# A change to a kernel

A Trainium2 kernel in raw Bass. Each change is traced through the code before it is run; then its result is given, and at the end why.

## The inputs

From the reference program:

~~~python
kernel_name = 'mk_xattn_ffn_d1_seqx_r4_b34ea5'
~~~

The reference program's inputs, by name, type and shape:

~~~text
x: float32 [8, 256, 256]
ctx_1024: float32 [8, 77, 256]
L0_xattn_ln_gamma: float32 [256]
L0_xattn_ln_beta: float32 [256]
L0_xattn_w_q: float32 [256, 1024]
L0_xattn_w_kv: float32 [256, 2048]
L0_xattn_w_out: float32 [1024, 256]
L0_xattn_b_out: float32 [256]
L0_xattn_gate: float32 [1]
L0_ffn_w_gate: int32 [768, 256]
L0_ffn_w_up: int32 [768, 256]
L0_ffn_w_down: int32 [256, 768]
~~~

## The kernel

This version passes the check below. Parts that the changes do not touch are left out, as marked.

~~~python
from contextlib import ExitStack
import concourse.bass as bass
from concourse import mybir
F32 = mybir.dt.float32
F32R = mybir.dt.float32r
I32 = mybir.dt.int32
ACT = mybir.ActivationFunctionType
ALU = mybir.AluOpType
AXIS_X = mybir.AxisListType.X
P = 128
BANK = 512
HEADS = 16
EPS = 1e-5
RSQRT_SEED = 0x5F3759DF
HOISTED = 2
MISC_BANKS = (6, 7, 3)
SCORE_BANKS = (0, 1, 2)
LAST_BANKS = (0, 1, 2, 4, 5, 6)
PE_ORDER = "T0 S2 T1 X1T S3 V0 XT G0 G1 G2 T2 G3 S0 T3 G4 G5 V1 S1 O0 O1 D0 D1".split()
DVE_ORDER = "LN1 M2 LN Z2 X1 M3 O0 H0 Z3 H1 H2 M0 H3 H4 O1 Z0 H5 M1 R0 Z1 R1 AG Y0 Y1".split()
ACT_ORDER = "Ta C0 C1 E2 X1 O0 X WO t0 t1 E3 t2 h0 C2 Tb t3 h1 C3 h2 t4 E0 h3 O1 h4 t5 h5 E1".split()
POOL_ORDER = "P2 Ta X h0 P3 B WO h1 h2 h3 h4 Tb P0 h5 P1 XS2".split()
SP_ORDER = "RES V LN OUT".split()
PE_START = "v0 XT v1 v2 v3 S0 v4 FL S1 v5 v6 v7 v8 v9".split()
ACT_START = "Ta X v0 v1 v2 v3 Tb v4 E0 v5 TG E1 v6 v7 v8 v9".split()
DVE_START = "LN B0 B1 B2 BC M0 BR s4 M1 Z0 Z1 s5 s6 s7 BI".split()
POOL_START = "XS F0 F1 F2 Ta X Tb P0 P1".split()
ACT_TS = "1 3 5 6 8 10 12 13 15".split()
STATS_AFTER = "k2 w0 w1 k3 k4 w2 t2 t3".split()
V_BANKS = (4, 5, None, 2, 3, 4, 5, None, 4, 5)
FIRST_X = 4
CTX_FIRST = 3
WARM_UP = (8, 2, 8, 2)
EXACT = 4096.0
QUANT = 1.0 / 127.0
def xattn_ffn_kernel(nc, x, ctx_in, ln_gamma, ln_beta, w_q, w_kv, w_out, b_out, gate,
                     w_gate, w_up, w_down, out):
    B, S, D = x.shape
    K = ctx_in.shape[1]
    INNER = w_q.shape[1]
    DH = INNER // HEADS
    HID = w_gate.shape[0]
    DC = D // P
    NT = S // P
    IC = INNER // P
    FC = HID // P
    HK = HEADS * K
    HG = HEADS // 2
    HB = HG // 2
    CR = B * K
    RC = (CR + P - 1) // P
    HALF = B // 2
    HC = HALF * K
    SCALE = DH ** -0.5
    NU = 2 * NT
    GK = HG * K
    BK = HB * K
    Q = NT * P
    WP = 4
    WK_AT = (0, 1, 2, 4, 6, IC)
    VS = 4
    LN_STEPS = 2 + 9
    X_STEPS = 4 + 12
# ... lines 64 to 67 left out
    v_scratch = nc.dram_tensor("v_scratch", (CR, INNER), F32, kind="Internal").ap()
    whole, weights_in, parts_in, before_loop = ExitStack(), ExitStack(), ExitStack(), ExitStack()
    with whole:
        def sem(name):
            return whole.enter_context(nc.semaphore(name))
        def sb(name, shape, dt=F32, where=whole):
            return where.enter_context(nc.sbuf_tensor(name, shape, dt))
# ... lines 75 to 78 left out
        ident = sb("ident", [P, P])
# ... lines 80 to 102 left out
        wg = sb("wg", [P, DC, HID], F32R)
        wu = sb("wu", [P, DC, HID], F32R)
        wd = sb("wd", [P, FC, D], F32R)
# ... lines 106 to 140 left out
        h_hi = sb("h_hi", [P, FC, Q], F32R)
        h_lo = sb("h_lo", [P, FC, Q], F32R)
        x1_hat = sb("x1_hat", [P, NT, D])
        x2_hi = sb("x2_hi", [P, DC, Q], F32R)
        x2_lo = sb("x2_lo", [P, DC, Q], F32R)
# ... lines 146 to 148 left out
        stream = sb("stream", [P, 2, NT, D])
        tanh_g = sb("tanh_g", [P, 2, Q])
        hid = sb("hid", [P, 2, Q])
        stats = sb("stats", [P, NT, 6])
        mv = sb("mv", [P, NT, 2])
        var_eps = sb("var_eps", [P, NT])
        rstd = sb("rstd", [P, NT])
        tmp = sb("tmp", [P, NT])
        spare = sb("spare", [P, 1])
        ps = whole.enter_context(nc.psum_tensor("ps", [P, 8, BANK], F32))
# ... lines 159 to 170 left out
        s_float = [sem(f"{n}_made_float") for n in ("wg", "wu", "wd")]
        s_large = [sem(f"largest_of_{n}") for n in ("wg", "wu", "wd")]
        s_row, s_rows = sem("largest_of_a_partition"), sem("largest_of_partitions_transposed")
        s_flag = sem("inexact_flag_step")
        s_wf = [sem(f"{n}_in_place") for n in ("wg", "wu", "wd")]
# ... lines 176 to 179 left out
        xt_done, x2t_done, gu_done = sem("xt_done"), sem("x2t_done"), sem("gu_done")
        down_done, proj_done = sem("down_done"), sem("proj_done")
        max_done, sub_done, sum_done, rec_done = sem("max_done"), sem("sub_done"), sem("sum_done"), sem("rec_done")
        olo_done, x2lo_done, gated, hid_done = sem("olo_done"), sem("x2lo_done"), sem("gated"), sem("hid_done")
        x1_done, stat_done, ln_step, x1hat_done = sem("x1_done"), sem("stat_done"), sem("ln_step"), sem("x1hat_done")
        aggr_done, spare_cleared = sem("aggr_done"), sem("spare_cleared")
        consts_set = sem("consts_set")
        xhat_done, y_done = sem("xhat_done"), sem("y_done")
        exp_done, pt_copied, ohi_done = sem("exp_done"), sem("pt_copied"), sem("ohi_done")
        thi_done, tanh_done, hhi_done = sem("thi_done"), sem("tanh_done"), sem("hhi_done")
        x2hi_done, xn_done, xnhi_done = sem("x2hi_done"), sem("xn_done"), sem("xnhi_done")
        probs_done, tlo_done, hlo_done = sem("probs_done"), sem("tlo_done"), sem("hlo_done")
        xres_biased, xnlo_done = sem("xres_biased"), sem("xnlo_done")
        shared = [n for n in PE_ORDER if n in ("X1T", "XT", "G0", "G1", "G2", "G3", "G4", "G5", "D0", "D1", "O0", "O1")]
        bank = {n: MISC_BANKS[i % len(MISC_BANKS)] for i, n in enumerate(shared)}
# ... lines 195 to 213 left out
        def wait(eng, s, value):
            if isinstance(value, int) and value <= 0:
                return
            eng.wait_ge(s, value)
# ... lines 218 to 246 left out
        def job_of(token):
            if token[0] == "v":
                return first_v + int(token[1:])
# ... lines 250 to 257 left out
        holder, before = {}, []
# ... lines 259 to 261 left out
        def evacuated(eng, n):
            if n in by_act:
                eng.wait_ge(s_act, by_act[n])
            if n in by_dve:
                eng.wait_ge(s_dve, by_dve[n])
        turn_parity = [0]
        def residual_of(b, ago=0):
            return stream[:, (turn_parity[0] + ago) % 2]
        def x_room(b):
            return x_ln[:] if b == 0 else x_rooms[:, (b - 1) % 4 * NT:((b - 1) % 4 + 1) * NT, :]
        def score_bank(b, u, r):
            return SCORE_BANKS[(2 * NU * b + 2 * u + r) % len(SCORE_BANKS)]
        def last(b):
            return isinstance(b, int) and b == B
        def hid_of(b, f):
            return t_all[:, 0, f, 0:Q] if last(b) else hid[:, f % 2, :]
        def tanh_of(b, f):
            return t_all[:, 1, f, 0:Q] if last(b) else tanh_g[:, f % 2, :]
        def gate_up_psum(b, f):
            return ps[:, LAST_BANKS[f], :] if last(b) else ps[:, bank[f"G{f}"], :]
        def rows(r):
            return min(P, CR - r * P)
        def psum_of(n):
            j, b = jobs[n], banks_of(n)[0]
            if j[0] == "ctx":
                return ps[:, b, 0:DC * P].rearrange("p (c r) -> p c r", c=DC)[:, :, 0:rows(j[1])]
            if j[0] == "v":
                return ps[0:rows(j[1]), b, :]
            if j[0] == "k":
                return ps[:, b:b + 2, 0:HC]
            if j[0] == "t":
                return ps[:, b:b + 2, 0:HC].rearrange("p e (b k) -> p e b k", k=K)
            return ps[:, b, :].rearrange("p (c r) -> p c r", c=2)
        def v_slot(r):
            return r if r < VS else VS - 2
# ... lines 297 to 308 left out
        def parts(n):
            j = jobs[n]
            if j[0] == "ctx":
                cols = slice(j[1] * P, j[1] * P + rows(j[1]))
                return [(psum_of(n), ct_hi[:, :, cols], ct_lo[:, :, cols])]
            if j[0] == "k":
                return [(psum_of(n), kt_hi[:, j[1], :].rearrange("p (n c) -> p n c", n=2),
                         kt_lo[:, j[1], :].rearrange("p (n c) -> p n c", n=2))]
            pairs = slice(2 * j[1], 2 * j[1] + 2)
            return [(psum_of(n), wqt_hi[:, pairs, :], wqt_lo[:, pairs, :])]
        def rsqrt(step, r, v, half, tmp):
            tt = nc.gpsimd.tensor_tensor
            n = v.shape[1]
            step(tt(half, v, consts[:, 1, 0:n], ALU.mult))
            step(nc.gpsimd.tensor_scalar(r.bitcast(I32), v.bitcast(I32), -0.5, RSQRT_SEED, ALU.mult, ALU.add))
            for _ in range(3):
                step(tt(tmp, r, r, ALU.mult))
                step(tt(tmp, tmp, half, ALU.mult))
                step(tt(tmp, tmp, consts[:, 2, 0:n], ALU.add))
                step(tt(r, tmp, r, ALU.mult))
        def start(order, stages):
            for name in order:
                part, fn, *args = stages.get(name, (None, None))
                if part == "start":
                    fn(*args)
                elif part == "next":
                    fn(0, *args)
                else:
                    stages["job"](job_of(name))
        def body(order, stages, b, now=True, ffn=True, nxt=True):
            turn_parity[0] = b % 2
            for name in order:
                part, fn, *args = stages[name]
                if part == "first" and b == 0:
                    fn(*args)
                if part == "now" and now:
                    fn(b, *args)
                if part == "ffn" and ffn:
                    fn(b, *args)
                if part == "ffn" and not ffn and "fill" in stages:
                    stages["fill"](name)
                if part == "next" and nxt:
                    fn(b + 1, *args)
        def first_round(order, stages):
            body(order, stages, 0, ffn=False)
        def other_rounds(order, stages):
            for b in range(1, B - 1):
                body(order, stages, b)
            body(order, stages, B - 1, nxt=False)
            body(order, stages, B, now=False, nxt=False)
        block = whole.enter_context(nc.Block())
        @block.sync
        def _(sp):
            def weights_in_place(i):
                if i == 1:
                    sp.wait_ge(s_wol, 1)
                if i == 2:
                    sp.wait_ge(s_ln, 2 * X_STEPS)
                for f in range(FC // 2):
                    evacuated(sp, first_f + i * FC // 2 + f)
                sp.dma_start((wg, wu, wd)[i][:].bitcast(F32), (wg_t, wu_t, wd_t)[i][:]).then_inc(s_wf[i], 16)
            def load_res(b):
                if isinstance(b, int) and b == 0:
                    sp.wait_ge(s_job, last_v + 1)
                if isinstance(b, int) and b == 1:
                    sp.wait_ge(s_wf[0], 16)
                if not (isinstance(b, int) and b < 2):
                    sp.wait_ge(y_out, 16 * (b - 1))
                sp.dma_start(residual_of(b), x_dram[:, b]).then_inc(xres_in, 16)
            def load_ln(n):
                if n < B:
                    sp.wait_ge(xhat_done, NT * n)
                    sp.dma_start(x_ln[:], x_dram[:, n]).then_inc(xln_in, 16)
            def store(b):
                if last(b):
                    for t in range(NT):
                        sp.wait_ge(y_done, NT * (b - 1) + t + 1)
                        sp.dma_start(out_dram[:, b - 1, t], residual_of(b, 1)[:, t]).then_inc(y_out, 16)
                    return
                sp.wait_ge(y_done, NT * b)
                sp.dma_start(out_dram[:, b - 1], residual_of(b, 1)).then_inc(y_out, 16)
# ... lines 390 to 409 left out
            def load_room(b):
                sp.dma_start(x_room(b), x_dram[:, b]).then_inc(s_xs[(b - 1) % 4], 16)
# ... lines 412 to 439 left out
                      "OUT": ("ffn", store), "V": ("next", load_v)}
            first_round(SP_ORDER, stages)
            other_rounds(SP_ORDER, stages)
            sp.wait_ge(y_out, 16 * (B - 1 + NT))
        @block.tensor
        def _(pe):
            mm = nc.tensor.matmul
# ... lines 447 to 521 left out
            def warm_up(at, times):
                for _ in range(times):
                    mm(ps[:, at, 0:P], ident[:], ident[:], start=True, stop=True)
            def transpose_largest():
                pe.wait_ge(s_row, 1)
                pe.wait_ge(xn_done, DC)
                nc.tensor.transpose(ps[0:1, bank["XT"], 0:P], largest_row[:], ident[:]).then_inc(s_rows, 1)
# ... lines 529 to 534 left out
            def claim(b, name):
                if isinstance(b, int) and b < 0:
                    return
                user = last_user(b, name)
                if user:
                    pe.wait_ge(*user)
# ... lines 541 to 605 left out
                                                  x_hat[:, t, c * P:(c + 1) * P], ident[:])
                ins.then_inc(xt_done, 1)
            def transpose_x1(b):
                if last(b):
                    warm_up(0, WARM_UP[2])
                pe.wait_ge(x1hat_done, NT * b)
                for c in range(DC):
                    for t in range(NT):
                        ins = nc.tensor.transpose(ps[:, bank["X1T"], c * Q + t * P:c * Q + (t + 1) * P],
                                                  x1_hat[:, t, c * P:(c + 1) * P], ident[:])
                ins.then_inc(x2t_done, 1)
                if last(b):
                    warm_up(0, WARM_UP[3])
            def whole(ap, general):
                return ap.bitcast(F32) if general else ap
            def gate_up(b, f, general):
                if f == 0:
                    pe.wait_ge(s_wf[0], 16)
                    pe.wait_ge(s_wf[1], 16)
                    pe.wait_ge(x2hi_done, b)
                if not last(b):
                    claim(b, f"G{f}")
                fs = slice(f * P, (f + 1) * P)
                o = gate_up_psum(b, f)
                for w, at in ((wg, 0), (wu, Q)):
                    for x2 in (x2_hi, x2_lo):
                        if f == 0 and at == 0 and x2 is x2_lo:
                            pe.wait_ge(x2lo_done, b)
                        for c in range(DC):
                            ins = mm(o[:, at:at + Q], whole(w[:, c, fs], general), whole(x2[:, c, :], general),
                                     start=x2 is x2_hi and c == 0, stop=x2 is x2_lo and c == DC - 1)
                ins.then_inc(gu_done, 1)
            def last_down(general):
                for f in range(FC):
                    pe.wait_ge(hlo_done, FC * (B - 1) + f + 1)
                    for t in range(NT):
                        o = ps[:, bank[f"D{t}"], 0:D]
                        ts = slice(t * P, (t + 1) * P)
                        mm(o, whole(h_hi[:, f, ts], general), whole(wd[:, f, :], general), start=f == 0, stop=False)
                        ins = mm(o, whole(h_lo[:, f, ts], general), whole(wd[:, f, :], general), start=False, stop=f == FC - 1)
                        if f == FC - 1:
                            ins.then_inc(down_done, 1)
            def down(b, t, general):
                if last(b):
                    if t == 0:
                        last_down(general)
                    return
                if t == 0:
                    pe.wait_ge(s_wf[2], 16)
                claim(b, f"D{t}")
                o = ps[:, bank[f"D{t}"], 0:D]
                ts = slice(t * P, (t + 1) * P)
                for f in range(FC):
                    if t == 0:
                        pe.wait_ge(hhi_done, FC * (b - 1) + f + 1)
                    mm(o, whole(h_hi[:, f, ts], general), whole(wd[:, f, :], general), start=f == 0, stop=False)
                    if t == 0:
                        pe.wait_ge(hlo_done, FC * (b - 1) + f + 1)
                    ins = mm(o, whole(h_lo[:, f, ts], general), whole(wd[:, f, :], general), start=False, stop=f == FC - 1)
                ins.then_inc(down_done, 1)
# ... lines 666 to 680 left out
            def stages_of(general):
                stages = {"X1T": ("ffn", transpose_x1), "XT": ("next", transpose_x)}
                for u in range(NU):
                    stages[f"S{u}"] = ("next" if u < HOISTED else "now", scores, u)
                    stages[f"T{u}"] = ("now", transpose_probs, u // NT, u % NT)
                for t in range(NT):
                    stages[f"V{t}"] = ("now", values, t)
                    stages[f"D{t}"] = ("ffn", down, t, general)
                    stages[f"O{t}"] = ("now", project, t)
                for f in range(FC):
                    stages[f"G{f}"] = ("ffn", gate_up, f, general)
                stages["job"], stages["fill"] = job, lambda name: job(stand_in[name])
                stages["FL"] = ("start", transpose_largest)
                return stages
            start(PE_START, stages_of(False))
            pe.wait_ge(s_flag, 2)
            inexact_here = pe.value_load(inexact[0:1, 0:1])
            with pe.If(inexact_here > 0):
                first_round(PE_ORDER, stages_of(True))
                other_rounds(PE_ORDER, stages_of(True))
            with pe.Else():
                first_round(PE_ORDER, stages_of(False))
                other_rounds(PE_ORDER, stages_of(False))
        @block.scalar
        def _(act):
            def copy(n):
                act.wait_ge(s_job, n + 1)
                if n < first_t:
                    for part in parts(n):
                        ins = nc.scalar.copy(part[1], part[0])
                    ins.then_inc(s_act, 1)
                else:
                    if jobs[n][0] == "v" and jobs[n][1] == VS:
                        act.wait_ge(s_vrow[v_slot(VS)], 16)
                    nc.scalar.copy(target(n), psum_of(n)).then_inc(s_act, 1)
            def wk_part(i):
                cols = slice(WK_AT[i] * P, WK_AT[i + 1] * P)
                act.wait_ge(s_wk[WK_AT[i] * WP // IC], 16)
                nc.scalar.copy(wk_hi[:, :, cols], wk_raw[:, :, cols]).then_inc(s_wkh, 1)
            def wout_hi():
                act.wait_ge(s_in["wo"], 16)
                act.wait_ge(s_job, last_v + 1)
                nc.scalar.copy(wo_hi[:], wo_raw[:]).then_inc(s_woh, 1)
# ... lines 724 to 732 left out
            def tanh_of_gate():
                act.wait_ge(s_in["small"], 64)
                nc.scalar.activation(tgate[:], tgate[:], ACT.Tanh).then_inc(s_tgate, 1)
            def exponentials(b, u):
                act.wait_ge(sub_done, 2 * (NU * b + u + 1))
                nc.scalar.activation(probs[:, u, :], probs[:, u, :], ACT.Exp, scale=SCALE).then_inc(exp_done, 1)
# ... lines 739 to 772 left out
            def affine_x(n):
# ... lines 774 to 779 left out
                for c in range(DC):
                    nc.scalar.activation(xn[:, c, :], ps[:, bank["XT"], c * Q:(c + 1) * Q], ACT.Identity,
                                         scale=gamma[:, c:c + 1], bias=beta[:, c:c + 1]).then_inc(xn_done, 1)
                act.wait_ge(xn_done, DC * (n + 1))
                if not (isinstance(n, int) and n == 0):
                    act.wait_ge(scores_done, 2 * NU * n)
                nc.scalar.copy(xn_hi[:], xn[:]).then_inc(xnhi_done, 1)
            def split_x2(b):
                act.wait_ge(x2t_done, b)
                nc.scalar.copy(x2_hi[:], ps[:, bank["X1T"], :].rearrange("p (c q) -> p c q", c=DC)).then_inc(x2hi_done, 1)
            def tanh(b, f):
                act.wait_ge(gu_done, FC * (b - 1) + f + 1)
                if f >= 2 and not last(b):
                    act.wait_ge(gated, FC * (b - 1) + f - 1)
                nc.scalar.activation(tanh_of(b, f), gate_up_psum(b, f)[:, 0:Q], ACT.Tanh,
                                     scale=QUANT / 2).then_inc(tanh_done, 1)
            def split_h(b, f):
                act.wait_ge(hid_done, FC * (b - 1) + f + 1)
                nc.scalar.copy(h_hi[:, f, :], hid_of(b, f)).then_inc(hhi_done, 1)
            stages = {"X1": ("ffn", split_x2), "X": ("next", affine_x),
                      "Ta": ("next", split_t, 0), "Tb": ("next", split_t, 1)}
# ... lines 801 to 805 left out
            for f in range(FC):
                stages[f"t{f}"] = ("ffn", tanh, f)
                stages[f"h{f}"] = ("ffn", split_h, f)
            stages["job"], stages["WO"], stages["TG"] = copy, ("first", wout_hi), ("start", tanh_of_gate)
            start(ACT_START, stages)
            first_round(ACT_ORDER, stages)
            other_rounds(ACT_ORDER, stages)
        @block.gpsimd
        def _(pool):
            nc.gpsimd.memset(ident[:], 0.0).then_inc(s_ident0, 1)
            pool.wait_ge(s_ident0, 1)
            nc.gpsimd.affine_select(out=ident[:], in_=ident[:], compare_op=ALU.not_equal, fill=1.0,
                                    base=0, pattern=[[-1, P]], channel_multiplier=1).then_inc(s_ident, 1)
            for i, value in enumerate((EPS, -0.5, 1.5)):
                nc.gpsimd.memset(consts[:, i, :], value).then_inc(consts_set, 1)
            for i in range(len(WK_AT) - 1):
                cols = slice(WK_AT[i] * P, WK_AT[i + 1] * P)
# ... lines 823 to 830 left out
            def step(ins):
                steps[0] += 1
                ins.then_inc(s_ln, 1)
                if steps[0] % X_STEPS > 0:
                    pool.wait_ge(s_ln, steps[0])
            def x_scales(first, end):
                pool.wait_ge(consts_set, 3)
                pool.wait_ge(s_aggr, NT * end)
                at = slice(NT * first, NT * end)
                step(nc.gpsimd.tensor_copy(mean1[:, at], mv1[:, at, 0]))
                step(nc.gpsimd.tensor_scalar(var1[:, at], mv1[:, at, 1], 1.0 + EPS, EPS * EPS, ALU.mult, ALU.add))
                rsqrt(step, rstd1[:, at], var1[:, at], half1[:, at], tmp1[:, at])
                assert steps[0] % X_STEPS == 0
            def to_float(i):
                name, raw = (("wg", wg_raw), ("wu", wu_raw), ("wd", wd_raw))[i]
                pool.wait_ge(s_in[name], 16)
                nc.gpsimd.tensor_copy(raw[:], raw[:].bitcast(I32)).then_inc(s_float[i], 1)
            def wout_lo():
                pool.wait_ge(s_woh, 1)
                nc.gpsimd.tensor_tensor(wo_lo[:], wo_raw[:], wo_hi[:].bitcast(F32), ALU.subtract).then_inc(s_wol, 1)
            def normalise(b, u):
                pool.wait_ge(rec_done, NU * b + u + 1)
                p = probs[:, u, :].rearrange("p (h k) -> p h k", k=K)
                nc.gpsimd.tensor_tensor(p, p, total[:, u, :].unsqueeze(2).to_broadcast([P, HG, K]),
                                        ALU.mult).then_inc(probs_done, 1)
            def split_t(n, g):
                pool.wait_ge(thi_done, 2 * n + g + 1)
                cols = slice(g * GK, (g + 1) * GK)
                nc.gpsimd.tensor_tensor(t_lo[:, :, cols], t_all[:, :, n, cols], t_hi[:, :, cols].bitcast(F32),
                                        ALU.subtract).then_inc(tlo_done, 1)
            def split_xn(n):
                pool.wait_ge(xnhi_done, n + 1)
                nc.gpsimd.tensor_tensor(xn_lo[:], xn[:], xn_hi[:].bitcast(F32), ALU.subtract).then_inc(xnlo_done, 1)
            def split_h(b, f):
                pool.wait_ge(hhi_done, FC * (b - 1) + f + 1)
                nc.gpsimd.tensor_tensor(h_lo[:, f, :], hid_of(b, f), h_hi[:, f, :].bitcast(F32),
                                        ALU.subtract).then_inc(hlo_done, 1)
            def bias_x(b):
                if isinstance(b, int) and b == 0:
                    pool.wait_ge(s_bias, 1)
                pool.wait_ge(xres_in, 16 * (b + 1))
                nc.gpsimd.tensor_tensor(residual_of(b), residual_of(b), bias[:].unsqueeze(1).to_broadcast([P, NT, D]),
                                        ALU.add).then_inc(xres_biased, 1)
            stages = {"Ta": ("next", split_t, 0), "Tb": ("next", split_t, 1), "B": ("now", bias_x),
                      "X": ("next", split_xn)}
            for u in range(NU):
                stages[f"P{u}"] = ("next" if u < HOISTED else "now", normalise, u)
            for f in range(FC):
                stages[f"h{f}"] = ("ffn", split_h, f)
            stages["XS"], stages["XS2"] = ("start", x_scales, 0, FIRST_X), ("first", x_scales, FIRST_X, B)
            stages["WO"] = ("first", wout_lo)
            for i in range(3):
                stages[f"F{i}"] = ("start", to_float, i)
            start(POOL_START, stages)
            first_round(POOL_ORDER, stages)
            other_rounds(POOL_ORDER, stages)
        @block.vector
        def _(dve):
            def copy(n):
                dve.wait_ge(s_job, n + 1)
                if n < first_t:
                    dve.wait_ge(s_act, by_act[n])
                    for psum, hi, lo in parts(n):
                        ins = nc.vector.tensor_tensor(lo, psum, hi.bitcast(F32), ALU.subtract)
                    ins.then_inc(s_dve, 1)
                else:
                    nc.vector.tensor_copy(target(n), psum_of(n)).then_inc(s_dve, 1)
# ... lines 898 to 908 left out
            def stats_of(b):
                for t in range(NT):
                    stat(NT * b + t)
            def gated_bias():
                dve.wait_ge(s_tgate, 1)
                nc.vector.tensor_scalar(bias[:], bias[:], tgate[:, 0:1], None, ALU.mult).then_inc(s_bias, 1)
            def largest_weight(i):
                dve.wait_ge(s_float[i], 1)
                raw = (wg_raw, wu_raw, wd_raw)[i]
                nc.vector.tensor_reduce(largest[:, i:i + 1], raw[:].rearrange("p a b -> p (a b)"), AXIS_X, ALU.max,
                                        apply_absolute_value=True).then_inc(s_large[i], 1)
            def largest_of_partition():
                for s in s_large:
                    dve.wait_ge(s, 1)
                nc.vector.reduce_max(largest_row[:], largest[:], AXIS_X).then_inc(s_row, 1)
            def exactness():
                dve.wait_ge(s_rows, 1)
                nc.vector.reduce_max(largest_of_all[:], ps[0:1, bank["XT"], 0:P], AXIS_X).then_inc(s_flag, 1)
                dve.wait_ge(s_flag, 1)
                nc.vector.tensor_scalar(inexact[:], largest_of_all[:], EXACT, None, ALU.is_gt).then_inc(s_flag, 1)
# ... lines 929 to 951 left out
            def sums(b, u):
                dve.wait_ge(exp_done, NU * b + u + 1)
                if not (isinstance(b, int) and b == 0):
                    dve.wait_ge(probs_done, NU * (b - 1) + u + 1)
                nc.vector.reduce_sum(total[:, u, :], probs[:, u, :].rearrange("p (h k) -> p h k", k=K),
                                     AXIS_X).then_inc(sum_done, 1)
                dve.wait_ge(sum_done, NU * b + u + 1)
                nc.vector.reciprocal(total[:, u, :], total[:, u, :]).then_inc(rec_done, 1)
            def split_o(b, g):
                for i in range(2):
                    n = 2 * g + i
                    dve.wait_ge(ohi_done, NU * b + n + 1)
                    if n == 0:
                        wait(dve, proj_done, NT * b)
                    nc.vector.tensor_tensor(o_lo[:, 2 * n:2 * n + 2, :],
                                            ps_p[:, i, :].rearrange("p (i q) -> p i q", i=2),
                                            o_hi[:, 2 * n:2 * n + 2, :].bitcast(F32), ALU.subtract).then_inc(olo_done, 1)
            def split_x2(b):
                dve.wait_ge(x2hi_done, b)
                nc.vector.tensor_tensor(x2_lo[:], ps[:, bank["X1T"], :].rearrange("p (c q) -> p c q", c=DC),
                                        x2_hi[:].bitcast(F32), ALU.subtract).then_inc(x2lo_done, 1)
            def hidden(b, f):
                n = FC * (b - 1) + f
                dve.wait_ge(tanh_done, n + 1)
                if f >= 2 and not last(b):
                    dve.wait_ge(hlo_done, n - 1)
                nc.vector.scalar_tensor_tensor(hid_of(b, f), tanh_of(b, f), 1.0,
                                               gate_up_psum(b, f)[:, 0:Q], ALU.add, ALU.mult).then_inc(gated, 1)
                dve.wait_ge(gated, n + 1)
                nc.vector.tensor_tensor(hid_of(b, f), hid_of(b, f), gate_up_psum(b, f)[:, Q:2 * Q],
                                        ALU.mult).then_inc(hid_done, 1)
            def normalise_x(n):
                if n in (0, FIRST_X):
                    dve.wait_ge(s_ln, X_STEPS if n == 0 else 2 * X_STEPS)
                dve.wait_ge(xln_in, 16 * (n + 1))
                if not (isinstance(n, int) and n == 0):
                    dve.wait_ge(xt_done, n)
                for t in range(NT):
                    col = NT * n + t
                    at = slice(col, col + 1) if isinstance(n, int) else bass.ds(col, 1)
                    nc.vector.tensor_scalar(x_hat[:, t, :], x_ln[:, t, :], mean1[:, at], rstd1[:, at],
                                            ALU.subtract, ALU.mult).then_inc(xhat_done, 1)
            def result(b, t):
                dve.wait_ge(down_done, NT * (b - 1) + t + 1)
                x1 = residual_of(b, 1)[:, t, :]
                nc.vector.scalar_tensor_tensor(x1, ps[:, bank[f"D{t}"], 0:D], 0.5 * QUANT ** 3, x1, ALU.mult, ALU.add).then_inc(y_done, 1)
            def residual(b, t):
                dve.wait_ge(proj_done, NT * b + t + 1)
                if t == 0:
                    dve.wait_ge(xres_biased, b + 1)
                x1 = residual_of(b)[:, t, :]
                nc.vector.scalar_tensor_tensor(x1, ps[:, bank[f"O{t}"], 0:D], tgate[:, 0:1], x1,
                                               ALU.mult, ALU.add).then_inc(x1_done, 1)
                dve.wait_ge(x1_done, NT * b + t + 1)
                nc.vector.bn_stats(stats[:, t, :], x1).then_inc(stat_done, 1)
            def aggregate(b):
                dve.wait_ge(stat_done, NT * (b + 1))
                nc.vector.memset(spare[:], 0.0).then_inc(spare_cleared, 1)
                for t in range(NT):
                    nc.vector.bn_aggr(mv[:, t, :], stats[:, t, :]).then_inc(aggr_done, 1)
                norm_scale(b)
            def norm_scale(b):
                dve.wait_ge(aggr_done, NT * (b + 1))
                done = [LN_STEPS * b]
                def step(ins):
                    done[0] += 1
                    ins.then_inc(ln_step, 1)
                    if done[0] < LN_STEPS * (b + 1):
                        dve.wait_ge(ln_step, done[0])
# ... lines 1021 to 1028 left out
            def normalise_x1(b):
                dve.wait_ge(ln_step, LN_STEPS * (b + 1))
                for t in range(NT):
                    nc.vector.tensor_scalar(x1_hat[:, t, :], residual_of(b, 1)[:, t, :], mv[:, t, 0:1], rstd[:, t:t + 1],
                                            ALU.subtract, ALU.mult).then_inc(x1hat_done, 1)
            stages = {"X1": ("ffn", split_x2), "LN": ("next", normalise_x), "AG": ("now", aggregate),
                      "LN1": ("ffn", lambda b: normalise_x1(b - 1))}
            for u in range(NU):
                stages[f"M{u}"] = ("next" if u < HOISTED else "now", maxima, u)
# ... lines 1038 to 1041 left out
                stages[f"R{t}"] = ("now", residual, t)
            for f in range(FC):
                stages[f"H{f}"] = ("ffn", hidden, f)
            for b in range(FIRST_X, B):
                stages[f"s{b}"] = ("start", stats_of, b)
            stages["BI"] = ("start", gated_bias)
            stages["job"] = copy
# ... lines 1049 to 1051 left out
            stages["fill"] = lambda name: copy(copied_at[name]) if name in copied_at else None
            start(DVE_START, stages)
            first_round(DVE_ORDER, stages)
            other_rounds(DVE_ORDER, stages)
_INS = ["x", "ctx_1024", "L0_xattn_ln_gamma", "L0_xattn_ln_beta", "L0_xattn_w_q", "L0_xattn_w_kv",
        "L0_xattn_w_out", "L0_xattn_b_out", "L0_xattn_gate", "L0_ffn_w_gate", "L0_ffn_w_up", "L0_ffn_w_down"]
def kernel(**inputs):
    import numpy as np
    import concourse.bacc as bacc
    from concourse.bass_utils import run_bass_kernel_spmd
    nc = bacc.Bacc("TRN2", target_bir_lowering=False, num_devices=1)
    arrays, args = {}, []
    for name in _INS:
        a = np.ascontiguousarray(inputs[name])
        arrays[f"in_{name}"] = a
        args.append(nc.dram_tensor(f"in_{name}", a.shape, mybir.dt.from_np(a.dtype), kind="ExternalInput").ap())
    shape = arrays["in_x"].shape
    args.append(nc.dram_tensor("out", shape, F32, kind="ExternalOutput").ap())
    xattn_ffn_kernel(nc, *args)
    r = run_bass_kernel_spmd(nc, [arrays], core_ids=[0])
    return r.results[0]["out"]
~~~

## The check

Each version is built for the chip and then run in the instruction-level simulator with its race detector on. The run must end, and the outputs must be finite and agree with the reference within bounds. A version can fail by a data race, a semaphore race, a deadlock, NaN or inf, wrong values, a read of memory that it has not written, or a refusal by the build. The simulator fills memory that was never written with NaN and refuses most reads of bytes that still belong to an earlier tile.

## Change 1, to the kernel above

~~~diff
--- before.py
+++ after.py
@@ -15,12 +15,19 @@
 HOISTED = 2
 MISC_BANKS = (6, 7, 3)
 SCORE_BANKS = (0, 1, 2)
-LAST_BANKS = (0, 1, 2, 4, 5, 6)
+LAST_BANKS = (1, 2, 4, 5, 0, 7)
+LAST_X1T_BANKS = (0, 6)
+LAST_DOWN_BANKS = (3, 6)
 PE_ORDER = "T0 S2 T1 X1T S3 V0 XT G0 G1 G2 T2 G3 S0 T3 G4 G5 V1 S1 O0 O1 D0 D1".split()
 DVE_ORDER = "LN1 M2 LN Z2 X1 M3 O0 H0 Z3 H1 H2 M0 H3 H4 O1 Z0 H5 M1 R0 Z1 R1 AG Y0 Y1".split()
 ACT_ORDER = "Ta C0 C1 E2 X1 O0 X WO t0 t1 E3 t2 h0 C2 Tb t3 h1 C3 h2 t4 E0 h3 O1 h4 t5 h5 E1".split()
 POOL_ORDER = "P2 Ta X h0 P3 B WO h1 h2 h3 h4 Tb P0 h5 P1 XS2".split()
 SP_ORDER = "RES V LN OUT".split()
+PE_END = "O0.7 O1.7 xa D0.7 ga0 ga1 ga2 ga3 ga4 ga5 xb D1.7 gb0 gb1 gb2 gb3 gb4 gb5 da db".split()
+ACT_END = "xa ta0 ta1 ha0 ta2 ha1 ta3 ha2 ta4 ha3 ta5 xb ha4 tb0 ha5 tb1 hb0 tb2 hb1 tb3 hb2 tb4 hb3 tb5 hb4 hb5".split()
+DVE_END = ("R0.7 na0 na1 na2 na3 na4 na5 na6 na7 na8 na9 na10 na11 la R1.7 xa nb0 nb1 nb2 Y0.7 nb3 nb4 Ha0 nb5 nb6 Ha1 nb7 nb8 Ha2 "
+           "nb9 nb10 nb11 lb Ha3 Ha4 xb Ha5 Hb0 Y1.7 Hb1 Hb2 Hb3 Hb4 Hb5 ya yb").split()
+POOL_END = "ha0 ha1 ha2 ha3 ha4 ha5 hb0 hb1 hb2 hb3 hb4 hb5".split()
 PE_START = "v0 XT v1 v2 v3 S0 v4 FL S1 v5 v6 v7 v8 v9".split()
 ACT_START = "Ta X v0 v1 v2 v3 Tb v4 E0 v5 TG E1 v6 v7 v8 v9".split()
 DVE_START = "LN B0 B1 B2 BC M0 BR s4 M1 Z0 Z1 s5 s6 s7 BI".split()
@@ -30,7 +37,7 @@
 V_BANKS = (4, 5, None, 2, 3, 4, 5, None, 4, 5)
 FIRST_X = 4
 CTX_FIRST = 3
-WARM_UP = (8, 2, 8, 2)
+WARM_UP = (8, 2)
 EXACT = 4096.0
 QUANT = 1.0 / 127.0
 def xattn_ffn_kernel(nc, x, ctx_in, ln_gamma, ln_beta, w_q, w_kv, w_out, b_out, gate,
@@ -264,9 +271,8 @@
                 eng.wait_ge(s_act, by_act[n])
             if n in by_dve:
                 eng.wait_ge(s_dve, by_dve[n])
-        turn_parity = [0]
         def residual_of(b, ago=0):
-            return stream[:, (turn_parity[0] + ago) % 2]
+            return stream[:, (b + ago) % 2]
         def x_room(b):
             return x_ln[:] if b == 0 else x_rooms[:, (b - 1) % 4 * NT:((b - 1) % 4 + 1) * NT, :]
         def score_bank(b, u, r):
@@ -279,6 +285,14 @@
             return t_all[:, 1, f, 0:Q] if last(b) else tanh_g[:, f % 2, :]
         def gate_up_psum(b, f):
             return ps[:, LAST_BANKS[f], :] if last(b) else ps[:, bank[f"G{f}"], :]
+        def tile(t):
+            return slice(t * P, (t + 1) * P)
+        def count_in_tile(t, f):
+            return FC * (B - 1) + FC * t + f + 1
+        def down_psum(b, t):
+            return ps[:, LAST_DOWN_BANKS[t] if last(b) else bank[f"D{t}"], 0:D]
+        def x1t_psum(t):
+            return ps[:, LAST_X1T_BANKS[t], 0:DC * P].rearrange("p (c q) -> p c q", c=DC)
         def rows(r):
             return min(P, CR - r * P)
         def psum_of(n):
@@ -335,10 +349,19 @@
                     fn(0, *args)
                 else:
                     stages["job"](job_of(name))
-        def body(order, stages, b, now=True, ffn=True, nxt=True):
-            turn_parity[0] = b % 2
+        def finish(order, stages):
+            for token in order:
+                name, _, b = token.partition(".")
+                part, fn, *args = stages[name]
+                if b:
+                    fn(int(b), *args)
+                else:
+                    fn(*args)
+        def body(order, stages, b, now=True, ffn=True, nxt=True, later=()):
             for name in order:
                 part, fn, *args = stages[name]
+                if f"{name}.{b}" in later:
+                    continue
                 if part == "first" and b == 0:
                     fn(*args)
                 if part == "now" and now:
@@ -351,11 +374,10 @@
                     fn(b + 1, *args)
         def first_round(order, stages):
             body(order, stages, 0, ffn=False)
-        def other_rounds(order, stages):
+        def other_rounds(order, stages, later=()):
             for b in range(1, B - 1):
                 body(order, stages, b)
-            body(order, stages, B - 1, nxt=False)
-            body(order, stages, B, now=False, nxt=False)
+            body(order, stages, B - 1, nxt=False, later=later)
         block = whole.enter_context(nc.Block())
         @block.sync
         def _(sp):
@@ -440,6 +462,7 @@
                       "OUT": ("ffn", store), "V": ("next", load_v)}
             first_round(SP_ORDER, stages)
             other_rounds(SP_ORDER, stages)
+            body(SP_ORDER, stages, B, now=False, nxt=False)
             sp.wait_ge(y_out, 16 * (B - 1 + NT))
         @block.tensor
         def _(pe):
@@ -606,16 +629,19 @@
                                                   x_hat[:, t, c * P:(c + 1) * P], ident[:])
                 ins.then_inc(xt_done, 1)
             def transpose_x1(b):
-                if last(b):
-                    warm_up(0, WARM_UP[2])
                 pe.wait_ge(x1hat_done, NT * b)
                 for c in range(DC):
                     for t in range(NT):
                         ins = nc.tensor.transpose(ps[:, bank["X1T"], c * Q + t * P:c * Q + (t + 1) * P],
                                                   x1_hat[:, t, c * P:(c + 1) * P], ident[:])
                 ins.then_inc(x2t_done, 1)
-                if last(b):
-                    warm_up(0, WARM_UP[3])
+            def transpose_x1_tile(t):
+                pe.wait_ge(x1hat_done, NT * (B - 1) + t + 1)
+                if t == 1:
+                    pe.wait_ge(x1_done, NT * B)
+                for c in range(DC):
+                    ins = nc.tensor.transpose(x1t_psum(t)[:, c, :], x1_hat[:, t, c * P:(c + 1) * P], ident[:])
+                ins.then_inc(x2t_done, 1)
             def whole(ap, general):
                 return ap.bitcast(F32) if general else ap
             def gate_up(b, f, general):
@@ -623,8 +649,7 @@
                     pe.wait_ge(s_wf[0], 16)
                     pe.wait_ge(s_wf[1], 16)
                     pe.wait_ge(x2hi_done, b)
-                if not last(b):
-                    claim(b, f"G{f}")
+                claim(b, f"G{f}")
                 fs = slice(f * P, (f + 1) * P)
                 o = gate_up_psum(b, f)
                 for w, at in ((wg, 0), (wu, Q)):
@@ -635,21 +660,34 @@
                             ins = mm(o[:, at:at + Q], whole(w[:, c, fs], general), whole(x2[:, c, :], general),
                                      start=x2 is x2_hi and c == 0, stop=x2 is x2_lo and c == DC - 1)
                 ins.then_inc(gu_done, 1)
-            def last_down(general):
+            def gate_up_tile(t, f, general):
+                if f == 0:
+                    pe.wait_ge(x2hi_done, B + t)
+                if t == 1:
+                    pe.wait_ge(hid_done, count_in_tile(0, f))
+                elif LAST_BANKS[f] == bank["D0"]:
+                    pe.wait_ge(y_done, NT * (B - 2) + 1)
+                fs = slice(f * P, (f + 1) * P)
+                o = gate_up_psum(B, f)
+                for w, at in ((wg, t * P), (wu, Q + t * P)):
+                    for x2 in (x2_hi, x2_lo):
+                        if f == 0 and w is wg and x2 is x2_lo:
+                            pe.wait_ge(x2lo_done, B + t)
+                        for c in range(DC):
+                            ins = mm(o[:, at:at + P], whole(w[:, c, fs], general), whole(x2[:, c, tile(t)], general),
+                                     start=x2 is x2_hi and c == 0, stop=x2 is x2_lo and c == DC - 1)
+                ins.then_inc(gu_done, 1)
+            def down_tile(t, general):
+                if t == 0:
+                    pe.wait_ge(y_done, NT * (B - 1))
+                o = ps[:, LAST_DOWN_BANKS[t], 0:D]
                 for f in range(FC):
-                    pe.wait_ge(hlo_done, FC * (B - 1) + f + 1)
-                    for t in range(NT):
-                        o = ps[:, bank[f"D{t}"], 0:D]
-                        ts = slice(t * P, (t + 1) * P)
-                        mm(o, whole(h_hi[:, f, ts], general), whole(wd[:, f, :], general), start=f == 0, stop=False)
-                        ins = mm(o, whole(h_lo[:, f, ts], general), whole(wd[:, f, :], general), start=False, stop=f == FC - 1)
-                        if f == FC - 1:
-                            ins.then_inc(down_done, 1)
+                    pe.wait_ge(hhi_done, count_in_tile(t, f))
+                    mm(o, whole(h_hi[:, f, tile(t)], general), whole(wd[:, f, :], general), start=f == 0, stop=False)
+                    pe.wait_ge(hlo_done, count_in_tile(t, f))
+                    ins = mm(o, whole(h_lo[:, f, tile(t)], general), whole(wd[:, f, :], general), start=False, stop=f == FC - 1)
+                ins.then_inc(down_done, 1)
             def down(b, t, general):
-                if last(b):
-                    if t == 0:
-                        last_down(general)
-                    return
                 if t == 0:
                     pe.wait_ge(s_wf[2], 16)
                 claim(b, f"D{t}")
@@ -690,6 +728,11 @@
                 for f in range(FC):
                     stages[f"G{f}"] = ("ffn", gate_up, f, general)
                 stages["job"], stages["fill"] = job, lambda name: job(stand_in[name])
+                for t in range(NT):
+                    stages["x" + "ab"[t]] = ("start", transpose_x1_tile, t)
+                    stages["d" + "ab"[t]] = ("start", down_tile, t, general)
+                    for f in range(FC):
+                        stages["g" + "ab"[t] + str(f)] = ("start", gate_up_tile, t, f, general)
                 stages["FL"] = ("start", transpose_largest)
                 return stages
             start(PE_START, stages_of(False))
@@ -697,10 +740,12 @@
             inexact_here = pe.value_load(inexact[0:1, 0:1])
             with pe.If(inexact_here > 0):
                 first_round(PE_ORDER, stages_of(True))
-                other_rounds(PE_ORDER, stages_of(True))
+                other_rounds(PE_ORDER, stages_of(True), PE_END)
+                finish(PE_END, stages_of(True))
             with pe.Else():
                 first_round(PE_ORDER, stages_of(False))
-                other_rounds(PE_ORDER, stages_of(False))
+                other_rounds(PE_ORDER, stages_of(False), PE_END)
+                finish(PE_END, stages_of(False))
         @block.scalar
         def _(act):
             def copy(n):
@@ -787,9 +832,19 @@
             def split_x2(b):
                 act.wait_ge(x2t_done, b)
                 nc.scalar.copy(x2_hi[:], ps[:, bank["X1T"], :].rearrange("p (c q) -> p c q", c=DC)).then_inc(x2hi_done, 1)
+            def split_x2_tile(t):
+                act.wait_ge(x2t_done, B + t)
+                nc.scalar.copy(x2_hi[:, :, tile(t)], x1t_psum(t)).then_inc(x2hi_done, 1)
+            def tanh_tile(t, f):
+                act.wait_ge(gu_done, count_in_tile(t, f))
+                nc.scalar.activation(tanh_of(B, f)[:, tile(t)], gate_up_psum(B, f)[:, tile(t)], ACT.Tanh,
+                                     scale=QUANT / 2).then_inc(tanh_done, 1)
+            def split_h_tile(t, f):
+                act.wait_ge(hid_done, count_in_tile(t, f))
+                nc.scalar.copy(h_hi[:, f, tile(t)], hid_of(B, f)[:, tile(t)]).then_inc(hhi_done, 1)
             def tanh(b, f):
                 act.wait_ge(gu_done, FC * (b - 1) + f + 1)
-                if f >= 2 and not last(b):
+                if f >= 2:
                     act.wait_ge(gated, FC * (b - 1) + f - 1)
                 nc.scalar.activation(tanh_of(b, f), gate_up_psum(b, f)[:, 0:Q], ACT.Tanh,
                                      scale=QUANT / 2).then_inc(tanh_done, 1)
@@ -806,10 +861,16 @@
             for f in range(FC):
                 stages[f"t{f}"] = ("ffn", tanh, f)
                 stages[f"h{f}"] = ("ffn", split_h, f)
+            for t in range(NT):
+                stages["x" + "ab"[t]] = ("start", split_x2_tile, t)
+                for f in range(FC):
+                    stages["t" + "ab"[t] + str(f)] = ("start", tanh_tile, t, f)
+                    stages["h" + "ab"[t] + str(f)] = ("start", split_h_tile, t, f)
             stages["job"], stages["WO"], stages["TG"] = copy, ("first", wout_hi), ("start", tanh_of_gate)
             start(ACT_START, stages)
             first_round(ACT_ORDER, stages)
-            other_rounds(ACT_ORDER, stages)
+            other_rounds(ACT_ORDER, stages, ACT_END)
+            finish(ACT_END, stages)
         @block.gpsimd
         def _(pool):
             nc.gpsimd.memset(ident[:], 0.0).then_inc(s_ident0, 1)
@@ -865,6 +926,10 @@
                 pool.wait_ge(hhi_done, FC * (b - 1) + f + 1)
                 nc.gpsimd.tensor_tensor(h_lo[:, f, :], hid_of(b, f), h_hi[:, f, :].bitcast(F32),
                                         ALU.subtract).then_inc(hlo_done, 1)
+            def split_h_tile(t, f):
+                pool.wait_ge(hhi_done, count_in_tile(t, f))
+                nc.gpsimd.tensor_tensor(h_lo[:, f, tile(t)], hid_of(B, f)[:, tile(t)], h_hi[:, f, tile(t)].bitcast(F32),
+                                        ALU.subtract).then_inc(hlo_done, 1)
             def bias_x(b):
                 if isinstance(b, int) and b == 0:
                     pool.wait_ge(s_bias, 1)
@@ -877,13 +942,16 @@
                 stages[f"P{u}"] = ("next" if u < HOISTED else "now", normalise, u)
             for f in range(FC):
                 stages[f"h{f}"] = ("ffn", split_h, f)
+                for t in range(NT):
+                    stages["h" + "ab"[t] + str(f)] = ("start", split_h_tile, t, f)
             stages["XS"], stages["XS2"] = ("start", x_scales, 0, FIRST_X), ("first", x_scales, FIRST_X, B)
             stages["WO"] = ("first", wout_lo)
             for i in range(3):
                 stages[f"F{i}"] = ("start", to_float, i)
             start(POOL_START, stages)
             first_round(POOL_ORDER, stages)
-            other_rounds(POOL_ORDER, stages)
+            other_rounds(POOL_ORDER, stages, POOL_END)
+            finish(POOL_END, stages)
         @block.vector
         def _(dve):
             def copy(n):
@@ -973,7 +1041,7 @@
             def hidden(b, f):
                 n = FC * (b - 1) + f
                 dve.wait_ge(tanh_done, n + 1)
-                if f >= 2 and not last(b):
+                if f >= 2:
                     dve.wait_ge(hlo_done, n - 1)
                 nc.vector.scalar_tensor_tensor(hid_of(b, f), tanh_of(b, f), 1.0,
                                                gate_up_psum(b, f)[:, 0:Q], ALU.add, ALU.mult).then_inc(gated, 1)
@@ -994,7 +1062,7 @@
             def result(b, t):
                 dve.wait_ge(down_done, NT * (b - 1) + t + 1)
                 x1 = residual_of(b, 1)[:, t, :]
-                nc.vector.scalar_tensor_tensor(x1, ps[:, bank[f"D{t}"], 0:D], 0.5 * QUANT ** 3, x1, ALU.mult, ALU.add).then_inc(y_done, 1)
+                nc.vector.scalar_tensor_tensor(x1, down_psum(b, t), 0.5 * QUANT ** 3, x1, ALU.mult, ALU.add).then_inc(y_done, 1)
             def residual(b, t):
                 dve.wait_ge(proj_done, NT * b + t + 1)
                 if t == 0:
@@ -1005,6 +1073,8 @@
                 dve.wait_ge(x1_done, NT * b + t + 1)
                 nc.vector.bn_stats(stats[:, t, :], x1).then_inc(stat_done, 1)
             def aggregate(b):
+                if b == B - 1:
+                    return
                 dve.wait_ge(stat_done, NT * (b + 1))
                 nc.vector.memset(spare[:], 0.0).then_inc(spare_cleared, 1)
                 for t in range(NT):
@@ -1031,6 +1101,45 @@
                 for t in range(NT):
                     nc.vector.tensor_scalar(x1_hat[:, t, :], residual_of(b, 1)[:, t, :], mv[:, t, 0:1], rstd[:, t:t + 1],
                                             ALU.subtract, ALU.mult).then_inc(x1hat_done, 1)
+            def scale_step_tile(t, i):
+                col = slice(t, t + 1)
+                done = LN_STEPS * (B - 1 + t)
+                if i == 0:
+                    dve.wait_ge(stat_done, NT * (B - 1) + t + 1)
+                    nc.vector.bn_aggr(mv[:, t, :], stats[:, t, :]).then_inc(aggr_done, 1)
+                    return
+                if i == 1:
+                    dve.wait_ge(aggr_done, NT * (B - 1) + t + 1)
+                    nc.vector.tensor_scalar(var_eps[:, col], mv[:, col, 1], EPS, None, ALU.add).then_inc(ln_step, 1)
+                    return
+                dve.wait_ge(ln_step, done + i - 1)
+                if i == 2:
+                    nc.vector.tensor_scalar(rstd[:, col].bitcast(I32), var_eps[:, col].bitcast(I32), -0.5, RSQRT_SEED,
+                                            ALU.mult, ALU.add).then_inc(ln_step, 1)
+                elif i % 3 == 0:
+                    nc.vector.tensor_tensor(tmp[:, col], rstd[:, col], rstd[:, col], ALU.mult).then_inc(ln_step, 1)
+                elif i % 3 == 1:
+                    nc.vector.scalar_tensor_tensor(tmp[:, col], tmp[:, col], -0.5, var_eps[:, col], ALU.mult,
+                                                   ALU.mult).then_inc(ln_step, 1)
+                else:
+                    nc.vector.scalar_tensor_tensor(rstd[:, col], tmp[:, col], 1.5, rstd[:, col], ALU.add,
+                                                   ALU.mult).then_inc(ln_step, 1)
+            def normalise_x1_tile(t):
+                dve.wait_ge(ln_step, LN_STEPS * (B + t))
+                nc.vector.tensor_scalar(x1_hat[:, t, :], residual_of(B, 1)[:, t, :], mv[:, t, 0:1], rstd[:, t:t + 1],
+                                        ALU.subtract, ALU.mult).then_inc(x1hat_done, 1)
+            def split_x2_tile(t):
+                dve.wait_ge(x2hi_done, B + t)
+                nc.vector.tensor_tensor(x2_lo[:, :, tile(t)], x1t_psum(t), x2_hi[:, :, tile(t)].bitcast(F32),
+                                        ALU.subtract).then_inc(x2lo_done, 1)
+            def hidden_tile(t, f):
+                n = count_in_tile(t, f)
+                h, psum = hid_of(B, f)[:, tile(t)], gate_up_psum(B, f)
+                dve.wait_ge(tanh_done, n)
+                nc.vector.scalar_tensor_tensor(h, tanh_of(B, f)[:, tile(t)], 1.0, psum[:, tile(t)], ALU.add,
+                                               ALU.mult).then_inc(gated, 1)
+                dve.wait_ge(gated, n)
+                nc.vector.tensor_tensor(h, h, psum[:, Q + t * P:Q + (t + 1) * P], ALU.mult).then_inc(hid_done, 1)
             stages = {"X1": ("ffn", split_x2), "LN": ("next", normalise_x), "AG": ("now", aggregate),
                       "LN1": ("ffn", lambda b: normalise_x1(b - 1))}
             for u in range(NU):
@@ -1042,6 +1151,15 @@
                 stages[f"R{t}"] = ("now", residual, t)
             for f in range(FC):
                 stages[f"H{f}"] = ("ffn", hidden, f)
+            for t in range(NT):
+                name = "ab"[t]
+                stages["l" + name] = ("start", normalise_x1_tile, t)
+                stages["x" + name] = ("start", split_x2_tile, t)
+                stages["y" + name] = ("start", result, B, t)
+                for i in range(LN_STEPS + 1):
+                    stages[f"n{name}{i}"] = ("start", scale_step_tile, t, i)
+                for f in range(FC):
+                    stages[f"H{name}{f}"] = ("start", hidden_tile, t, f)
             for b in range(FIRST_X, B):
                 stages[f"s{b}"] = ("start", stats_of, b)
             stages["BI"] = ("start", gated_bias)
@@ -1052,7 +1170,8 @@
             stages["fill"] = lambda name: copy(copied_at[name]) if name in copied_at else None
             start(DVE_START, stages)
             first_round(DVE_ORDER, stages)
-            other_rounds(DVE_ORDER, stages)
+            other_rounds(DVE_ORDER, stages, DVE_END)
+            finish(DVE_END, stages)
 _INS = ["x", "ctx_1024", "L0_xattn_ln_gamma", "L0_xattn_ln_beta", "L0_xattn_w_q", "L0_xattn_w_kv",
         "L0_xattn_w_out", "L0_xattn_b_out", "L0_xattn_gate", "L0_ffn_w_gate", "L0_ffn_w_up", "L0_ffn_w_down"]
 def kernel(**inputs):
~~~

### Trace

1. The hunks, in order.
 - Constants: `LAST_BANKS` becomes (1, 2, 4, 5, 0, 7). New are `LAST_X1T_BANKS` (0, 6), `LAST_DOWN_BANKS` (3, 6), four `*_END` lists and a two-element `WARM_UP`.
 - `residual_of`: the slot of `stream` comes from the argument `b` instead of `turn_parity[0]`, which is removed.
 - Helpers `tile`, `count_in_tile`, `down_psum`, `x1t_psum`.
 - `finish` and `later`: body B goes away on the compute engines; SP keeps it.
 - Tensor engine: tile versions of the transpose, gate/up and down; the `last(b)` branches go.
 - Scalar: tile versions of the x2 split, tanh and h split.
 - GpSimd: a tile version of the h split.
 - Vector: `result` uses `down_psum`, `aggregate` returns at B-1, and tile versions of scale, normalise, split and hidden are added.

2. Banks. `shared` in `PE_ORDER` order is X1T, XT, G0..G5, O0, O1, D0, D1. Cycling (6, 7, 3) gives X1T 6, XT 7, G0 3, G1 6, G2 7, G3 3, G4 6, G5 7, O0 3, O1 6, D0 7, D1 3. `.7` and `s4..s7` give B = 8, and NT = 2, FC = 6.

3. Can `xa` in bank 0 meet a reader of scores? It waits `x1hat_done` ≥ 15. Bodies 1 to 7 of LN1 give 14, and `la` gives the 15th, behind every M and Z of round 7 on the in-order Vector queue. The lines of `scores` and `maxima` are left out, so only this order is established.

4. Can `xb` in bank 6 meet R1.7, which reads O1's bank 6? `pe.wait_ge(x1_done, NT * B)` asks for 16, which R1.7's own increment supplies. Closed there.

5. Gate/up tiles. `ga4` writes bank 0, where `xa` put its transpose. `ga0` has already waited `x2lo_done` ≥ 8, and seven earlier bodies gave 7, so the eighth is the Vector split's read of bank 0, itself behind the Scalar copy. `ga5` writes bank 7 = D0 and waits `y_done` ≥ 13; Y0.7 gives NT*6+1 = 13. Tile 1 waits `hid_done` ≥ 42+f+1, past both readers of that bank. `start` clears written-bits of the bank, as the Trainium skill's PSUM page says, but each earlier group there is finished, so its data stays.

6. Down tiles. `da` writes bank 3 and waits `y_done` ≥ 14, which is Y1.7, the reader of D1's bank 3. `db` in bank 6 follows `gb` on the in-order tensor queue; `gb0` waited `x2lo_done` ≥ 9, the read of bank 6.

7. Does the tail deadlock? `ga5` needs Y0.7, which stands before Ha0 on Vector and needs only D0.7, earlier on the tensor queue. Vector `xb` stands after Ha4 and needs Scalar `xb` (after ta5, so ga5) and tensor `xb`. Tensor `xb` needs `lb`, before Ha3. Y1.7 stands after Hb0; `gb0` follows D1.7. No cycle appears. The last counts, `ln_step` 11*8 and 11*9, agree with ten steps plus the missing one? `scale_step_tile` runs i = 0..11, of which i = 1..11 increment: 11 each. They agree.

8. The changed `residual_of`, site by site. Which batch does each argument mean?
 - `bias_x(b)` and `residual(b, t)` are "now": slot b%2, as before.
 - `result(b, t)` is "ffn", called with the body number: `residual_of(b, 1)` is (b+1)%2 = (b-1)%2, as before.
 - `store(b)` likewise; at b = 8 it gives slot 1, batch 7's.
 - `load_res(b)`: its stage entry is left out. Its waits (`y_out, 16 * (b - 1)` before refilling) and `xres_in, 16 * (b + 1)` in `bias_x` match batch b in slot b%2.
 - `normalise_x1_tile` uses `residual_of(B, 1)`: slot 1, batch 7. Right.
 - `normalise_x1(b)` is left unchanged, with its stage `"LN1": ("ffn", lambda b: normalise_x1(b - 1))`. Its argument is the body number minus one, that is, the batch itself; `dve.wait_ge(ln_step, LN_STEPS * (b + 1))` confirms it.

9. By hand for LN1. Before: in body 1 `turn_parity` was 1, so `residual_of(b, 1)` gave (1+1)%2 = 0, batch 0's slot, whatever the argument. Now: body 1 calls `normalise_x1(0)`, and `residual_of(0, 1)` gives (0+1)%2 = 1. Body 2 calls `normalise_x1(1)`: (1+1)%2 = 0, while batch 1 lies in slot 1. Body 7 calls `normalise_x1(6)`: 7%2 = 1, while batch 6 lies in slot 0. Every normal round reads the opposite slot.

10. Who writes the slot it now reads? In body 1, slot 1 is the destination of `sp.dma_start(residual_of(b), x_dram[:, b]).then_inc(xres_in, 16)` with b = 1, issued once `s_wf[0]` reaches 16. Does Vector order itself after that DMA before LN1? LN1 is the first name in `DVE_ORDER`. Its wait is on `ln_step`, which Vector itself increments. The printed `xres_in` wait is on GpSimd in `bias_x(1)`; Vector's wait on `xres_biased` ≥ 2 stands in R0.1, much later than LN1. The bias of round 0 only gives `xres_biased` 1, for slot 0. `load_ln` completions use another semaphore, and the DMA page of the Trainium skill says DMAs on one queue do not order each other's completion. So the read of `stream[:, 1]` and the DMA's write of it are unordered.

11. Is there a reverse order, the read before the DMA? `load_res(1)` waits only on `s_wf[0]`, which does not come from LN1. So neither direction is ordered. In body 2 the DMA of batch 2 into slot 0 waits `y_out` ≥ 16, again not tied to LN1.2's read of slot 0.

12. What about GpSimd's in-place bias in slot 1? In round 1 `h0` stands before `B` in `POOL_ORDER`, and h0 needs H0, after LN1, so that write follows the read. The DMA remains the unordered partner.

13. Consequences if the race were overlooked: `mv` and `rstd` of batch 0 would be applied to x of batch 1, giving wrong x1_hat for seven batches. If the DMA came late, slot 1 would be unwritten by its loader. Either is met behind the unordered access itself.

14. Weighing. The tail's banks and counts hold on the printed lines. The certain fault is `normalise_x1` reading slot (batch+1)%2, the slot being refilled by an SP DMA with no ordering wait, first in body 1. Wrong values rank second, since they too follow on any schedule; an unwritten read ranks third, as it depends on timing. The race detector should name the DMA write of `stream` against Vector's read.

Verdict before the run: it fails with a data race (chance of passing: 3 in 100).

### Result

The version read memory that it had not written, or went out of bounds.

~~~text
RuntimeError: Attempt to read data for sbuf tensor stream (id: 71) accessed memory that's potentially conflicting with
  - wg_t (line 81, 
~~~

## Trying a fix

Steps 8 and 9 of the trace found the fault: `normalise_x1(0)` in body 1 reads `stream` slot 1. The message shows step 13's unwritten-slot outcome: those bytes still conflict with `wg_t`. It is cut after "line 81, ". The repair must name the batch's own slot.

~~~diff
--- before.py
+++ after.py
@@ -1100,5 +1100,5 @@
                 dve.wait_ge(ln_step, LN_STEPS * (b + 1))
                 for t in range(NT):
-                    nc.vector.tensor_scalar(x1_hat[:, t, :], residual_of(b, 1)[:, t, :], mv[:, t, 0:1], rstd[:, t:t + 1],
+                    nc.vector.tensor_scalar(x1_hat[:, t, :], residual_of(b)[:, t, :], mv[:, t, 0:1], rstd[:, t:t + 1],
                                             ALU.subtract, ALU.mult).then_inc(x1hat_done, 1)
             def scale_step_tile(t, i):
~~~

`normalise_x1(b)` gets the batch number, so `residual_of(b)` gives slot b%2, which `residual(b, t)` wrote earlier on Vector; batches 0 to 6 again read the slots of the passing kernel. `result`, `store` and `normalise_x1_tile` take a body number and rightly keep the 1. No wait, count or space changes. The main risk is a second fault in the tail, which the failing run did not reach, or a use of `residual_of` in a left-out line. Chance of passing: 88 in 100.

The patched version passed the check.

The pass confirms that the failing access was the slot read in `normalise_x1`, and that the tail passes too; the patched version was not run on a chip. The patch cures the fault, adds no wait and gives up no part of the change; no other place needs mending on the printed lines. The forecast says `normalise_x1_tile` takes "a body number": it takes tile `t` and passes `B` itself. The body named in the cause is likely, as the message gives none.

## Why change 1 failed

The rule is in the check above: most reads of bytes still belonging to an earlier tile are refused.

Slot 1 is first filled by `load_res(1)`, behind `sp.wait_ge(s_wf[0], 16)`: completion of the DMA that copies `wg_t` into `wg`. That wait suggests that slot 1 is the part of `stream` that shares bytes with `wg_t`, which is only likely, as the line that allocates `wg_t` is left out.

The passing kernel was protected by `turn_parity[0] = b % 2`, which followed the body, whatever the argument. A chip would be harmed (not run): in body 1 the code normalises the wrong batch or old weight bytes with batch 0's `mv` and `rstd`, and later bodies also read the wrong slot.

The trace in hindsight. Steps 8 and 9 reach the faulty line, and the pass of the patched version bears them out. The prediction went wrong in steps 13 and 14, which expect the race report and rank the unwritten read third, "as it depends on timing". It was assumed that the detector would speak before the memory check: step 13's "Either is met behind the unordered access itself" is the false sentence. Step 14 also calls the slot "being refilled", though in body 1 the DMA is its first fill.

Step 10 quoted the wait on `s_wf[0]` without asking why loading a residual should wait for a weight copy. With `(wg_t, wu_t, wd_t)[i][:]` as that copy's source, the wait points to shared bytes. LN1 opens `DVE_ORDER` and waits nothing from SP, so an early read meets the earlier tile's bytes.

The missing order of steps 10 and 11 is real, but is not what was reported. The trace found no fault in the tail, and none showed in the run of the patched version.

To carry over. When a buffer helper stops using a global round counter and uses its argument, evaluate every caller, lambdas that shift the argument included. If the wrong slot results, ask which earlier tile owned those bytes before the first load, as a wait like the one on `s_wf[0]` hints.
